# Start-up re-schedule: early TX/TR transposes, first gate matmuls, rhs quantisation on GpSimd, and the chunk 4–5 layernorm and quantise steps moved into or within the first slots of the main loop

A Trainium2 kernel in raw Bass for eight cores, reviewed for correctness before it was run.

## The reference

~~~python
import numpy as np
import jax
import jax.numpy as jnp
def _softmax(x, axis=-1):
    return jax.nn.softmax(x, axis=axis)
def _gelu(x):
    return jax.nn.gelu(x, approximate=True)
def _silu(x):
    return jax.nn.silu(x)
def _sigmoid(x):
    return jax.nn.sigmoid(x)
def _layernorm(x, axis=-1, eps=1e-5):
    m = jnp.mean(x, axis=axis, keepdims=True)
    v = jnp.var(x, axis=axis, keepdims=True)
    return (x - m) / jnp.sqrt(v + eps)
def _scatter_add(tgt, idx, src, axis=0):
    return tgt.at[idx].add(src)
def _segment_sum(src, seg, n):
    return jax.ops.segment_sum(src, seg, n)
kernel_name = 'mk_recurrent_d1_jaxref_1024_83c431'
def setup_inputs(seed: int = 0):
    np.random.seed(seed)
    _w = jnp.asarray
    def _L0_attn_setup():
        import jax, jax.numpy as jnp
        import numpy as np
        D_MODEL = 1024
        NHEAD = 16
        HEAD_DIM = D_MODEL // NHEAD
        WINDOW = 128
        BATCH = 2
        SEQ = 4096
        def _sliding_window_attention(q, k, v, window):
            B, H, S, D = q.shape
            W = window
            nc = S // W
            qc = q.reshape(B, H, nc, W, D)
            kb = k.reshape(B, H, nc, W, D)
            vb = v.reshape(B, H, nc, W, D)
            kprev = jnp.pad(kb, ((0, 0), (0, 0), (1, 0), (0, 0), (0, 0)))[:, :, :-1]
            vprev = jnp.pad(vb, ((0, 0), (0, 0), (1, 0), (0, 0), (0, 0)))[:, :, :-1]
            k2 = jnp.concatenate([kprev, kb], axis=3)
            v2 = jnp.concatenate([vprev, vb], axis=3)
            scores = jnp.einsum('bhcid,bhcjd->bhcij', qc, k2) / jnp.sqrt(jnp.asarray(D, dtype=q.dtype))
            i = jnp.arange(W)[:, None]
            j = jnp.arange(2 * W)[None, :]
            band = (j >= i + 1) & (j <= i + W)
            c = jnp.arange(nc)[:, None, None]
            valid = band[None] & ((c > 0) | (j[None] >= W))
            neg_inf = jnp.asarray(-jnp.inf, dtype=scores.dtype)
            scores = jnp.where(valid[None, None], scores, neg_inf)
            attn = jax.nn.softmax(scores, axis=-1)
            out = jnp.einsum('bhcij,bhcjd->bhcid', attn, v2)
            return out.reshape(B, H, S, D)
        key = jax.random.key(seed)
        kx, kq, kk, kv, ko = jax.random.split(key, 5)
        scale = 0.02
        return {'x': jax.random.normal(kx, (BATCH, SEQ, D_MODEL), dtype=jnp.float32), 'Wq': jax.random.normal(kq, (D_MODEL, D_MODEL), dtype=jnp.float32) * scale, 'Wk': jax.random.normal(kk, (D_MODEL, D_MODEL), dtype=jnp.float32) * scale, 'Wv': jax.random.normal(kv, (D_MODEL, D_MODEL), dtype=jnp.float32) * scale, 'Wo': jax.random.normal(ko, (D_MODEL, D_MODEL), dtype=jnp.float32) * scale}
    _L0_attn_in = _L0_attn_setup()
    def _L0_ffn_setup():
        import jax, jax.numpy as jnp
        import numpy as np
        INT8_MAX = 127.0
        def _absmax_scale(x, axes):
            amax = jnp.max(jnp.abs(x), axis=axes, keepdims=True)
            return jnp.maximum(amax, 1e-12) / INT8_MAX
        key = jax.random.key(seed)
        k1, k2 = jax.random.split(key)
        lhs = jax.random.normal(k1, (4, 8192, 1024), dtype=jnp.float32)
        rhs = jax.random.normal(k2, (1024, 1024), dtype=jnp.float32)
        return {'lhs': lhs, 'rhs': rhs}
    _L0_ffn_in = _L0_ffn_setup()
    _d = {
        "L0_attn_x": _L0_attn_in["x"],
        "L0_attn_Wq": _L0_attn_in["Wq"],
        "L0_attn_Wk": _L0_attn_in["Wk"],
        "L0_attn_Wv": _L0_attn_in["Wv"],
        "L0_attn_Wo": _L0_attn_in["Wo"],
        "L0_ffn_rhs": _L0_ffn_in["rhs"],
    }
    _x0 = _d["L0_attn_x"]
    _d["L0_attn_x"] = jax.random.normal(jax.random.fold_in(jax.random.key(seed), 1), (16, 2048, 1024), dtype=_x0.dtype)
    del _x0
    return _d
def reference(L0_attn_x, L0_attn_Wq, L0_attn_Wk, L0_attn_Wv, L0_attn_Wo, L0_ffn_rhs):
    def _L0_attn_ref(x, Wq, Wk, Wv, Wo):
        import jax, jax.numpy as jnp
        import numpy as np
        D_MODEL = 1024
        NHEAD = 16
        HEAD_DIM = D_MODEL // NHEAD
        WINDOW = 128
        BATCH = 2
        SEQ = 4096
        def _sliding_window_attention(q, k, v, window):
            B, H, S, D = q.shape
            W = window
            nc = S // W
            qc = q.reshape(B, H, nc, W, D)
            kb = k.reshape(B, H, nc, W, D)
            vb = v.reshape(B, H, nc, W, D)
            kprev = jnp.pad(kb, ((0, 0), (0, 0), (1, 0), (0, 0), (0, 0)))[:, :, :-1]
            vprev = jnp.pad(vb, ((0, 0), (0, 0), (1, 0), (0, 0), (0, 0)))[:, :, :-1]
            k2 = jnp.concatenate([kprev, kb], axis=3)
            v2 = jnp.concatenate([vprev, vb], axis=3)
            scores = jnp.einsum('bhcid,bhcjd->bhcij', qc, k2) / jnp.sqrt(jnp.asarray(D, dtype=q.dtype))
            i = jnp.arange(W)[:, None]
            j = jnp.arange(2 * W)[None, :]
            band = (j >= i + 1) & (j <= i + W)
            c = jnp.arange(nc)[:, None, None]
            valid = band[None] & ((c > 0) | (j[None] >= W))
            neg_inf = jnp.asarray(-jnp.inf, dtype=scores.dtype)
            scores = jnp.where(valid[None, None], scores, neg_inf)
            attn = jax.nn.softmax(scores, axis=-1)
            out = jnp.einsum('bhcij,bhcjd->bhcid', attn, v2)
            return out.reshape(B, H, S, D)
        B, S, E = x.shape
        q = (x @ Wq.T).reshape(B, S, NHEAD, HEAD_DIM).transpose(0, 2, 1, 3)
        k = (x @ Wk.T).reshape(B, S, NHEAD, HEAD_DIM).transpose(0, 2, 1, 3)
        v = (x @ Wv.T).reshape(B, S, NHEAD, HEAD_DIM).transpose(0, 2, 1, 3)
        attn_out = _sliding_window_attention(q, k, v, WINDOW)
        attn_out = attn_out.transpose(0, 2, 1, 3).reshape(B, S, E)
        return attn_out @ Wo.T
    def _L0_ffn_ref(lhs, rhs):
        import jax, jax.numpy as jnp
        import numpy as np
        INT8_MAX = 127.0
        def _absmax_scale(x, axes):
            amax = jnp.max(jnp.abs(x), axis=axes, keepdims=True)
            return jnp.maximum(amax, 1e-12) / INT8_MAX
        lhs_scale = _absmax_scale(lhs, (2,))
        rhs_scale = _absmax_scale(rhs, (0,))
        q_lhs = jnp.clip(jnp.round(lhs / lhs_scale), -INT8_MAX, INT8_MAX).astype(jnp.int8)
        q_rhs = jnp.clip(jnp.round(rhs / rhs_scale), -INT8_MAX, INT8_MAX).astype(jnp.int8)
        acc = jax.lax.dot_general(q_lhs, q_rhs, (((2,), (0,)), ((), ())), preferred_element_type=jnp.int32)
        return acc.astype(jnp.float32) * lhs_scale * rhs_scale
    x = L0_attn_x
    xn = _layernorm(x, axis=-1)
    s = _L0_attn_ref(xn, L0_attn_Wq, L0_attn_Wk, L0_attn_Wv, L0_attn_Wo)
    g = _silu(_L0_ffn_ref(xn, L0_ffn_rhs))
    x = x + s * g
    return x
~~~

## The kernel before

This version passed the check below.

~~~python
import numpy as np
import ml_dtypes
import concourse.bass as bass
import concourse.mybir as mybir
from concourse.bass_utils import run_bass_kernel_spmd
from contextlib import ExitStack
F32 = mybir.dt.float32
BF16 = mybir.dt.bfloat16
AF = mybir.ActivationFunctionType
ALU = mybir.AluOpType
AX = mybir.AxisListType
MAGIC = 12582912.0
NC = 32
NSEQ = 16
D = 1024
VW = 16 * 65
XS, XR, QLR, VR, NSM = 4, 3, 6, 6, 6
MEAN, VAR, VE, Y0, YT, RSTD, AMAX, MX, LSH, REC, SQN, BNS = 0, 1, 2, 3, 4, 5, 6, 7, 8, 9, 10, 12
SMW = 24
C_MAGIC, C_NHALF, C_RST, C_RAM, C_RSC, C_RS = 144, 146, 148, 156, 164, 176
NPRE, NTL = 6, 4
class Tokens:
    def __init__(self, named=None):
        self.count = {}
        self.named = named if named is not None else {}
        self.emit = named is not None
    def add(self, sem, n, tag):
        c = self.count.get(sem, 0) + n
        self.count[sem] = c
        if tag is not None:
            self.named[(sem, tag)] = c
def halves(k, *idx):
    return [(k, i, h) for i in idx for h in range(2)]
def slot_gaps(c):
    s = c // 2
    x = [("KQ"[c % 2 == 0], s + 1, g) for g in range(4)]
    v, f, o = halves("V", c + 2), halves("F", c), halves("O", c - 1)
    if c == 0:
        return [halves("TX", 4, 5), halves("V", 4)[:1], halves("V", 4)[1:], []]
    if c == 1:
        v, f1 = halves("V", 5), [("F", i, 1) for i in range(2)]
        return [halves("TR", 4, 5), v[:1] + halves("TR", 6, 7), v[1:] + [("RS", 0, 1)] + f1[:1], f1[1:]]
    if c == 2:
        o0 = halves("O", 0)
        return [x[:2], x[2:] + o0[:1], o0[1:] + o[:1], o[1:] + f]
    if c == 3:
        return [x[:2], x[2:], f[:1], f[1:] + o]
    if c == NC - 2:
        return [f[:1], f[1:], o[:1], o[1:]]
    if c == NC - 1:
        return [f[:1], f[1:], o[:1] + [("TA", c, 0)], o[1:] + [("TA", c, 1)]]
    return [x[:2], x[2:] + v[:1], v[1:] + f[:1], f[1:] + o]
def pe_order():
    one = lambda gs: [("G", [g], range(8)) for g in gs]
    ks = lambda k, s: [(k, s, g) for g in range(4)]
    q0, q1, k0, k1 = ks("Q", 0), ks("Q", 1), ks("K", 0), ks("K", 1)
    v0, v1 = halves("V", 0, 1), halves("V", 2, 3)
    each = lambda gs, steps: [("G", [g], steps) for g in gs]
    out = one(halves("TX", 0, 1)) + [("G", q0, range(4))] + one(halves("TX", 2)) + [("G", q0, range(4, 5))]
    out += one(halves("TX", 3)) + [("G", q1, range(5)), ("G", q0, range(5, 6)), ("G", q1, range(5, 6))]
    out += each(q0 + q1, range(6, 8))
    out += [("G", k0, range(4)), ("G", k1, range(4))] + each(k0 + k1, range(4, 8))
    out += one(halves("TL", 0, 1))
    out += [("G", v0, range(4)), ("G", v1, range(4))] + each(v0 + v1, range(4, 8))
    out += one(halves("TL", 2, 3) + halves("TR", 0, 1, 2, 3) + [("RS", 0, 0), ("F", 0, 0), ("F", 1, 0)])
    for c in range(NC):
        for b, gap in enumerate(slot_gaps(c)):
            out.append(("S", c, b))
            if b:
                out.append(("A", c, b - 1))
            elif c:
                out.append(("A", c - 1, 3))
            out += one(gap)
    last = halves("O", NC - 1)
    out += [("A", NC - 1, 3)] + one([("TA", NC - 1, 2)])
    out += [("G", [g], range(6)) for g in last] + one([("TA", NC - 1, 3)])
    out += [("G", [g], range(6, 8)) for g in last]
    return out
def evacuator(g):
    k, i, h = g
    if k in ("TX", "TL", "TR"):
        return "av"[h == 0]
    if k in ("Q", "K"):
        return "av"[i == 1]
    return "v" if k in "FO" else "a"
def build():
    nc = bass.Bass("TRN2", target_bir_lowering=False)
    dram = lambda n, shp, dt, k="ExternalInput": nc.dram_tensor(n, shp, dt, kind=k).ap()
    x_h = dram("x", [NC * 128, D], F32)
    w_hs = [dram(n, [D, D], F32) for n in ("wqt", "wkt", "wvt", "wot")]
    rhst_h = dram("rhst", [D, D], F32)
    mask_h = dram("mask", [128, 256], BF16)
    ident_h = dram("ident", [128, 128], BF16)
    y_h = dram("y", [NC * 128, D], F32, "ExternalOutput")
    order = pe_order()
    groups = list(dict.fromkeys(g for o in order if o[0] == "G" for g in o[1]))
    early = halves("TX", 2, 3) + [("Q", 1, g) for g in range(4)] + [("K", 1, g) for g in range(4)]
    early += halves("V", 2, 3) + halves("TL", 2, 3) + halves("TR", 0, 1, 2, 3) + [("RS", 0, 0)]
    bank, before = {}, {}
    for r, gs in enumerate(([g for g in groups if g not in early], early)):
        for i, g in enumerate(gs):
            bank[g] = 4 * r + i % 4
            if i >= 4:
                before[g] = gs[i - 4]
    with ExitStack() as es:
        sb = lambda n, cols, dt: es.enter_context(nc.sbuf_tensor(n, [128, cols], dt))
        wq, wk, wv, wo = [sb(n, 8192, BF16) for n in ("wq", "wk", "wv", "wo")]
        qrhs = sb("qrhs", 8192, BF16)
        xs = [sb(f"xs{i}", 1024, F32) for i in range(XS)]
        xr = [sb(f"xr{i}", 1024, F32) for i in range(XR)]
        xnr = [sb(f"xnr{i}", 1024, BF16) for i in range(2)]
        qlr = [sb(f"qlr{i}", 1024, BF16) for i in range(2)]
        xnt = [sb(f"xnt{i}", 2048, BF16) for i in range(2)]
        qlt = [sb(f"qlt{i}", 1024, BF16) for i in range(QLR)]
        qt = [sb(f"qt{i}", 2048, BF16) for i in range(2)]
        kt = [sb(f"kt{i}", 2048, BF16) for i in range(2)]
        vv = [sb(f"vv{i}", VW, BF16) for i in range(VR)]
        ee = [sb(f"ee{i}", 1024, BF16) for i in range(4)]
        ao = [sb(f"ao{i}", 1024, BF16) for i in range(2)]
        aot = [sb(f"aot{i}", 1024, BF16) for i in range(2)]
        zb, tb = sb("zz", 1024, F32), sb("tt", 1024, F32)
        zz, tt = [[t[:, h * 512:(h + 1) * 512] for h in range(2)] for t in (zb, tb)]
        gg = [sb(f"gg{i}", 1024, F32) for i in range(2)]
        rsb = sb("rsb", 1024, F32)
        mask = sb("mask_s", 256, BF16)
        ones = sb("ones_s", 128, F32)
        ident = sb("ident_s", 128, BF16)
        sm = sb("sm", 192, F32)
        ps = lambda n, cols: es.enter_context(nc.psum_tensor(n, [128, cols], F32))
        pj = [ps(f"pj{i}", 512) for i in range(4)]
        psc = ps("psc", 1024)
        pav = [ps(f"pav{i}", 512) for i in range(2)]
        banks = [p[:] for p in pj + pav] + [psc[:, 0:512], psc[:, 512:1024]]
        names = ["t", "a", "v", "p", "lm", "li", "stl"]
        names += [f"w{w}{k}" for w in "qkvo" for k in range(8)]
        names += [f"lx{i}" for i in range(XS)] + [f"lr{i}" for i in range(XR)] + [f"st{i}" for i in range(XR)]
        names += [f"{n}{i}" for n in ("txn", "tql", "tao") for i in range(2)]
        names += [f"rh{i}" for i in range(7)]
        S = {n: es.enter_context(nc.semaphore("s_" + n)) for n in names}
        nc.const_aps.register(F32, MAGIC, sm[:, C_MAGIC:C_MAGIC + 1])
        block = es.enter_context(nc.Block())
        tok = [Tokens()]
        def op(fn, sem=None, tag=None, n=1):
            if tok[0].emit:
                i = fn()
                if sem is not None:
                    i.then_inc(S[sem], n)
            if sem is not None:
                tok[0].add(sem, n, tag)
        def need(eng, sem, tag):
            if tok[0].emit:
                eng.wait_ge(S[sem], tok[0].named[(sem, tag)])
        def landed(eng, sem, nth):
            if tok[0].emit:
                eng.wait_ge(S[sem], 16 * (nth + 1))
        def own(eng, sem):
            if tok[0].emit:
                eng.wait_ge(S[sem], tok[0].count[sem])
        def col(c, k, n=1):
            b = (c % NSM) * SMW + k
            return sm[:, b:b + n]
        def view(t, off, *dims):
            return bass.AP(t, off, [[t.shape[1], 128]] + [list(d) for d in dims])
        stage = [gg[0], gg[1], zb, tb, xr[0], xr[1], xr[2], tb]
        rst_bf = [aot[0], aot[1], ao[0], ao[1]] + aot * 2
        def emptied(eng, g):
            need(eng, evacuator(g), ("ev",) + g)
        def load_x(sync, c):
            if c >= XS:
                need(sync, "v", ("ql", c - XS))
            op(lambda: sync.dma_start(xs[c % XS][:], x_h[c * 128:(c + 1) * 128, :]), f"lx{c % XS}", c, 16)
        def load_xr(sync, c):
            if c >= XR:
                landed(sync, f"st{c % XR}", c // XR - 1)
            elif c < 3:
                need(sync, "p", ("rcast", 7))
            op(lambda: sync.dma_start(xr[c % XR][:], x_h[c * 128:(c + 1) * 128, :]), f"lr{c % XR}", c, 16)
        def t_xn(sync, c):
            need(sync, "v", ("xn", c))
            sp = c // 2 - 2
            need(sync, "t", ("V", 2 * sp + 1, 1))
            need(sync, "t", ("K", sp, 3))
            o = view(xnt[(c // 2) % 2], (c % 2) * 128, (256, 8), (1, 128))
            op(lambda: sync.dma_start_transpose(o, view(xnr[c % 2], 0, (128, 8), (1, 128))), f"txn{c % 2}", c, 16)
        def t_ql(sync, c):
            need(sync, "v", ("ql", c))
            if c >= QLR:
                need(sync, "t", ("F", c - QLR, 1))
            op(lambda: sync.dma_start_transpose(view(qlt[c % QLR], 0, (128, 8), (1, 128)),
                                                view(qlr[c % 2], 0, (128, 8), (1, 128))), f"tql{c % 2}", c, 16)
        def t_ao(sync, c):
            need(sync, "v", ("norm", c, 3))
            need(sync, "t", ("O", c - 2, 1) if c >= 2 else ("TR", 6 + c, 1))
            op(lambda: sync.dma_start_transpose(view(aot[c % 2], 0, (128, 8), (1, 128)),
                                                view(ao[c % 2], 0, (128, 8), (1, 128))), f"tao{c % 2}", c, 16)
        def store(sync, c):
            need(sync, "p", ("add", c, 1))
            op(lambda: sync.dma_start(y_h[c * 128:(c + 1) * 128, :], xr[c % XR][:]), f"st{c % XR}", c, 16)
        def store_last(sync):
            c = NC - 1
            for h, sem in enumerate((f"st{c % XR}", "stl")):
                need(sync, "pv"[h], ("add", c, h))
                op(lambda h=h: sync.dma_start(y_h[c * 128:(c + 1) * 128, h * 512:(h + 1) * 512],
                                              xr[c % XR][:, h * 512:(h + 1) * 512]), sem, c, 16)
        def load_rh(sync, i):
            if i == 7:
                need(sync, "p", ("rcast", 3))
            op(lambda: sync.dma_start(stage[i][:], rhst_h[i * 128:(i + 1) * 128, :]), f"rh{i % 7}", i, 16)
        def emit_sync(sync):
            for c in range(4):
                load_x(sync, c)
            landed(sync, "wk4", 0)
            for i in range(4):
                load_rh(sync, i)
            landed(sync, "wv2", 0)
            load_x(sync, 4)
            load_x(sync, 5)
            landed(sync, "wv6", 0)
            for i in range(4, 8):
                load_rh(sync, i)
            load_x(sync, 6)
            for c in range(NC):
                if c:
                    t_ao(sync, c - 1)
                if 2 <= c < NC - 5:
                    load_x(sync, c + 5)
                if c:
                    load_xr(sync, c - 1)
                if c >= 2:
                    store(sync, c - 2)
                if 2 <= c < NC - 4:
                    t_xn(sync, c + 4)
                if c < NC - 4:
                    t_ql(sync, c + 4)
            load_xr(sync, NC - 1)
            store(sync, NC - 2)
            store_last(sync)
            for i in range(XR):
                landed(sync, f"st{i}", (NC - 1 - i) // XR)
            landed(sync, "stl", 0)
        def bn(v, c):
            landed(v, f"lx{c % XS}", c // XS)
            for h in range(2):
                op(lambda h=h: v.bn_stats(col(c, BNS + 6 * h, 6), xs[c % XS][:, h * 512:(h + 1) * 512]), "v")
            own(v, "v")
            op(lambda: v.bn_aggr(col(c, MEAN, 2), col(c, BNS, 12)), "v", ("bn", c))
        def ev_t(eng, g):
            k, i, h = g
            need(eng, "t", g)
            if k == "TX":
                if i >= 4:
                    need(eng, "t", ("V", 2 * (i // 2 - 2) + 1, 1))
                dst = view(xnt[(i // 2) % 2], (i % 2) * 128 + h * 1024, (256, 4), (1, 128))
            elif k == "TL":
                dst = view(qlt[i % QLR], h * 512, (128, 4), (1, 128))
            elif k == "TR":
                dst = view(qrhs, i * 128 + h * 4096, (1024, 4), (1, 128))
            else:
                dst = view(aot[i % 2], h * 256, (128, 2), (1, 128))
            n = 256 if k == "TA" else 512
            src = banks[bank[g]][:, 0:n // 2].bitcast(BF16).rearrange("p (k t) -> p k t", t=128)
            if evacuator(g) == "v":
                op(lambda: eng.tensor_copy(dst, src), "v", ("ev",) + g)
            else:
                op(lambda: eng.copy(dst, src), "a", ("ev",) + g)
        def xn(v, c):
            need(v, "p", ("rstd", c if c >= NPRE else c - c % 2))
            if 2 <= c < NPRE + 2:
                need(v, "t", ("TX", c - 2, 1))
            elif c >= 2:
                landed(v, f"txn{c % 2}", (c - 2 - NPRE) // 2)
            op(lambda: v.tensor_scalar(xnr[c % 2][:], xs[c % XS][:], col(c, MEAN), col(c, RSTD),
                                       ALU.subtract, ALU.mult), "v", ("xn", c))
        def amax(v, c):
            need(v, "a", ("cen", c))
            op(lambda: v.reduce_max(col(c, AMAX), xs[c % XS][:], AX.X, apply_absolute_value=True), "v")
            need(v, "p", ("rstd", c if c >= NPRE else c - c % 2))
            own(v, "v")
            op(lambda: v.tensor_scalar(col(c, MX), col(c, AMAX), col(c, RSTD), 1e-12, ALU.mult, ALU.max), "v")
            own(v, "v")
            op(lambda: v.reciprocal(col(c, REC), col(c, MX)), "v")
            op(lambda: v.tensor_scalar_mul(col(c, LSH), col(c, MX), 0.5 / 127.0), "v", ("lsh", c))
            own(v, "v")
            op(lambda: v.tensor_scalar(col(c, SQN), col(c, REC), -127.0, col(c, RSTD), ALU.mult, ALU.mult),
               "v", ("sq", c))
        def ql(v, c):
            need(v, "a", ("qp", c))
            if 2 <= c < NTL + 2:
                need(v, "t", ("TL", c - 2, 1))
            elif c >= 2:
                landed(v, f"tql{c % 2}", (c - 2 - NTL) // 2)
            op(lambda: v.tensor_scalar(qlr[c % 2][:], xs[c % XS][:], -MAGIC, None, ALU.add), "v", ("ql", c))
        def msk(v, c, b):
            need(v, "a", ("exp", c, b))
            if c == 0 and b == 0:
                landed(v, "lm", 0)
            e = ee[b]
            if c % NSEQ:
                a = view(e, 0, (256, 4), (1, 256))
                m = view(mask, 0, (0, 4), (1, 256))
            else:
                a = view(e, 128, (256, 4), (1, 128))
                m = view(mask, 128, (0, 4), (1, 128))
            op(lambda: v.tensor_tensor(a, a, m, ALU.mult), "v", ("mask", c, b))
        def norm(v, c, b):
            need(v, "t", ("A", c, b))
            if b == 0:
                if c >= 2:
                    landed(v, f"tao{c % 2}", c // 2 - 1)
            p = pav[b % 2]
            rc = sm[:, C_RS + 4 * (b % 2):C_RS + 4 * (b % 2) + 4]
            op(lambda: v.reciprocal(rc, view(p, 64, (66, 4))), "v")
            own(v, "v")
            op(lambda: v.tensor_tensor(view(ao[c % 2], b * 256, (64, 4), (1, 64)), view(p, 0, (66, 4), (1, 64)),
                                       bass.AP(sm, C_RS + 4 * (b % 2), [[192, 128], [1, 4], [0, 64]]), ALU.mult),
               "v", ("norm", c, b))
        def zev(v, c, h):
            need(v, "t", ("F", c, h))
            if c == 0:
                emptied(v, ("RS", 0, h))
                need(v, "p", ("rcast", 3))
            else:
                need(v, "v", ("g", c - 1, h))
            op(lambda: v.scalar_tensor_tensor(zz[h], banks[bank["F", c, h]], col(c, LSH),
                                              rsb[:, h * 512:(h + 1) * 512], ALU.mult, ALU.mult),
               "v", ("ev", "F", c, h))
        def gate(v, c, h):
            need(v, "a", ("tanh", c, h))
            g = gg[c % 2][:, h * 512:(h + 1) * 512]
            op(lambda: v.scalar_tensor_tensor(g, g, 1.0, zz[h], ALU.add, ALU.mult), "v", ("g", c, h))
        def t1(v, c, h):
            need(v, "t", ("O", c, h))
            need(v, "v", ("g", c, h))
            need(v, "p", ("add", c - 1, h) if c else ("rcast", 7))
            op(lambda: v.tensor_tensor(tt[h], banks[bank["O", c, h]], gg[c % 2][:, h * 512:(h + 1) * 512],
                                       ALU.mult), "v", ("ev", "O", c, h))
        def add_last(v):
            c = NC - 1
            landed(v, f"lr{c % XR}", c // XR)
            own(v, "v")
            r = xr[c % XR][:, 512:1024]
            op(lambda: v.tensor_tensor(r, tt[1], r, ALU.add), "v", ("add", c, 1))
        def rabs(v, i):
            landed(v, f"rh{i % 7}", i // 7)
            op(lambda: v.reduce_max(sm[:, C_RAM + i:C_RAM + i + 1], stage[i][:], AX.X,
                                    apply_absolute_value=True), "v")
        def rscale(v, i):
            ram, rsc, rst = [sm[:, o + i:o + i + 2] for o in (C_RAM, C_RSC, C_RST)]
            own(v, "v")
            op(lambda: v.tensor_scalar(ram, ram, 1e-12, None, ALU.max), "v")
            own(v, "v")
            op(lambda: v.reciprocal(rsc, ram), "v")
            op(lambda: v.tensor_scalar_mul(rst, ram, 1.0 / 127.0), "v")
            own(v, "v")
            op(lambda: v.tensor_scalar_mul(rsc, rsc, 127.0), "v", ("rsc", i))
        def rdiag(v, h):
            need(v, "v", ("rsc", 4 * h + 2))
            if h == 0:
                landed(v, "li", 0)
            op(lambda: v.tensor_tensor(view(rsb, h * 512, (128, 4), (1, 128)), view(ident, 0, (0, 4), (1, 128)),
                                       bass.AP(sm, C_RST + 4 * h, [[192, 128], [1, 4], [0, 128]]), ALU.mult),
               "v", ("rdiag", h))
        def evac_v(v, g):
            k, i, h = g
            if k in ("Q", "K"):
                need(v, "t", g)
                dst = (qt if k == "Q" else kt)[i % 2]
                op(lambda: v.tensor_copy(dst[:, h * 512:(h + 1) * 512], banks[bank[g]]), "v", ("ev",) + g)
            elif k == "F":
                zev(v, i, h)
            elif k == "O":
                t1(v, i, h)
            elif evacuator(g) == "v":
                ev_t(v, g)
        def emit_vector(v):
            op(lambda: v.memset(sm[:, C_MAGIC:C_MAGIC + 1], MAGIC), "v")
            op(lambda: v.memset(sm[:, C_NHALF:C_NHALF + 1], -0.5), "v", ("const", 0))
            op(lambda: v.memset(ones[:], 1.0), "v", ("const", 1))
            for i in range(VR):
                op(lambda i=i: v.memset(view(vv[i], 64, (65, 16)), 1.0), "v", ("ones", i))
            bn(v, 0)
            bn(v, 1)
            bn(v, 2)
            xn(v, 0)
            xn(v, 1)
            evac_v(v, ("TX", 0, 0))
            bn(v, 3)
            evac_v(v, ("TX", 1, 0))
            amax(v, 0)
            xn(v, 2)
            xn(v, 3)
            evac_v(v, ("TX", 2, 0))
            ql(v, 0)
            amax(v, 1)
            evac_v(v, ("TX", 3, 0))
            ql(v, 1)
            amax(v, 2)
            amax(v, 3)
            for g in range(4):
                evac_v(v, ("Q", 1, g))
            rabs(v, 0)
            rabs(v, 1)
            rscale(v, 0)
            evac_v(v, ("K", 1, 0))
            evac_v(v, ("K", 1, 1))
            rabs(v, 2)
            evac_v(v, ("K", 1, 2))
            evac_v(v, ("K", 1, 3))
            evac_v(v, ("TL", 0, 0))
            evac_v(v, ("TL", 1, 0))
            ql(v, 2)
            ql(v, 3)
            rabs(v, 3)
            rscale(v, 2)
            rdiag(v, 0)
            bn(v, 4)
            bn(v, 5)
            evac_v(v, ("TL", 2, 0))
            evac_v(v, ("TL", 3, 0))
            for i in range(4):
                evac_v(v, ("TR", i, 0))
            xn(v, 4)
            xn(v, 5)
            rabs(v, 4)
            zev(v, 0, 0)
            rabs(v, 5)
            rscale(v, 4)
            gate(v, 0, 0)
            zev(v, 1, 0)
            rabs(v, 6)
            gate(v, 1, 0)
            extra = {(0, 1): [(rabs, 7), (rscale, 6)], (0, 2): [(rdiag, 1)], (0, 3): [(amax, 4)], (1, 1): [(ql, 4)],
                     (1, 2): [(amax, 5)], (2, 0): [(ql, 5)]}
            held, gates = None, []
            for c in range(NC):
                ln = 2 <= c < NC - 4
                for b, gap in enumerate(slot_gaps(c)):
                    if held:
                        evac_v(v, held)
                        if held[0] == "F":
                            gates.append(held[1:])
                        held = None
                    if b:
                        norm(v, c, b - 1)
                    elif c:
                        norm(v, c - 1, 3)
                    msk(v, c, b)
                    if ln and b == 0:
                        bn(v, c + 4)
                    for g in gates:
                        gate(v, *g)
                    gates = []
                    for f, i in extra.get((c, b), []):
                        f(v, i)
                    if ln and b == 1:
                        xn(v, c + 4)
                        amax(v, c + 4)
                    if ln and b == 2:
                        ql(v, c + 4)
                    todo = [g for g in gap if evacuator(g) == "v"]
                    if b == 3 and todo:
                        held = todo.pop()
                    for g in todo:
                        evac_v(v, g)
                        if g[0] == "F":
                            gates.append(g[1:])
            evac_v(v, held)
            norm(v, NC - 1, 3)
            t1(v, NC - 1, 0)
            t1(v, NC - 1, 1)
            add_last(v)
        def cen(a, c):
            need(a, "v", ("bn", c))
            need(a, "v", ("xn", c))
            op(lambda: a.activation(xs[c % XS][:], xs[c % XS][:], AF.Identity, scale=-1.0, bias=col(c, MEAN)),
               "a", ("cen", c))
        def qp(a, c):
            need(a, "v", ("sq", c))
            op(lambda: a.activation(xs[c % XS][:], xs[c % XS][:], AF.Copy, scale=col(c, SQN), bias=MAGIC),
               "a", ("qp", c))
        def rq(a, i):
            need(a, "v", ("rsc", i - i % 2))
            st = stage[i]
            op(lambda: a.activation(st[:], st[:], AF.Copy, scale=sm[:, C_RSC + i:C_RSC + i + 1], bias=MAGIC),
               "a", ("rq", i))
        def ev_qk(a, k, s, g):
            need(a, "t", (k, s, g))
            dst = (qt if k == "Q" else kt)[s % 2]
            op(lambda: a.copy(dst[:, g * 512:(g + 1) * 512], banks[bank[k, s, g]]), "a", ("ev", k, s, g))
        def ev_v(a, c, h):
            need(a, "t", ("V", c, h))
            if h == 0 and c < VR:
                need(a, "v", ("ones", c))
            op(lambda: a.copy(view(vv[c % VR], h * 8 * 65, (65, 8), (1, 64)),
                              banks[bank["V", c, h]].rearrange("p (n d) -> p n d", d=64)), "a", ("ev", "V", c, h))
        def ex(a, c, b):
            need(a, "t", ("S", c, b))
            if c:
                need(a, "t", ("A", c - 1, b))
            if c % NSEQ:
                o, i = ee[b][:], psc[:]
            else:
                o, i = view(ee[b], 128, (256, 4), (1, 128)), view(psc, 128, (256, 4), (1, 128))
            op(lambda: a.activation(o, i, AF.Exp, scale=0.125), "a", ("exp", c, b))
        def th(a, c, h):
            need(a, "v", ("ev", "F", c, h))
            if c >= 2:
                need(a, "v", ("ev", "O", c - 2, h))
            op(lambda: a.activation(gg[c % 2][:, h * 512:(h + 1) * 512], zz[h][:], AF.Tanh), "a", ("tanh", c, h))
        def evac_a(a, g):
            k, i, h = g
            if k in ("Q", "K"):
                ev_qk(a, *g)
            elif k == "V":
                ev_v(a, i, h)
            elif k == "RS":
                need(a, "t", g)
                op(lambda: a.copy(rsb[:, h * 512:(h + 1) * 512], banks[bank[g]]), "a", ("ev",) + g)
            elif evacuator(g) == "a":
                ev_t(a, g)
        def emit_scalar(a):
            op(lambda: a.dma_start(ident[:], ident_h[:]), "li", 0, 16)
            op(lambda: a.dma_start(mask[:], mask_h[:]), "lm", 0, 16)
            op(lambda: a.preload_act_table(AF.Exp))
            need(a, "v", ("const", 0))
            evac_a(a, ("TX", 0, 1))
            cen(a, 0)
            evac_a(a, ("TX", 1, 1))
            cen(a, 1)
            qp(a, 0)
            evac_a(a, ("TX", 2, 1))
            cen(a, 2)
            evac_a(a, ("TX", 3, 1))
            cen(a, 3)
            qp(a, 1)
            for g in range(4):
                ev_qk(a, "Q", 0, g)
            qp(a, 2)
            qp(a, 3)
            for g in range(4):
                ev_qk(a, "K", 0, g)
            rq(a, 0)
            rq(a, 1)
            evac_a(a, ("TL", 0, 1))
            evac_a(a, ("TL", 1, 1))
            rq(a, 2)
            rq(a, 3)
            for g in halves("V", 0, 1, 2, 3):
                evac_a(a, g)
            for g in halves("TL", 2, 3) + halves("TR", 0, 1, 2, 3) + [("RS", 0, 0)]:
                evac_a(a, g)
            cen(a, 4)
            cen(a, 5)
            rq(a, 4)
            th(a, 0, 0)
            rq(a, 5)
            th(a, 1, 0)
            extra = {(0, 1): [(rq, 6)], (0, 2): [(rq, 7)], (1, 0): [(qp, 4)], (1, 3): [(qp, 5)]}
            tanhs = []
            for c in range(NC):
                ln = 2 <= c < NC - 4
                for b, gap in enumerate(slot_gaps(c)):
                    ex(a, c, b)
                    for g in tanhs:
                        th(a, *g)
                    if ln and b == 1:
                        cen(a, c + 4)
                    if ln and b == 2:
                        qp(a, c + 4)
                    for f, i in extra.get((c, b), []):
                        f(a, i)
                    for g in gap:
                        evac_a(a, g)
                    tanhs = [g[1:] for g in gap if g[0] == "F"]
            for b in (2, 3):
                evac_a(a, ("TA", NC - 1, b))
        def group_steps(t, g):
            k, i, j = g
            p = banks[bank[g]]
            if k == "RS":
                yield [lambda: t.matmul(p, ones[:], rsb[:, j * 512:(j + 1) * 512], start=True, stop=True)]
            elif k[0] == "T":
                src = {"TX": xnr, "TL": qlr, "TA": ao}.get(k)
                src, n = (src[i % 2], 4 if k != "TA" else 2) if src else (rst_bf[i], 4)
                o = p[:, 0:n * 64].bitcast(BF16)
                yield [(lambda m=m: t.transpose(o[:, m * 128:(m + 1) * 128],
                                                src[:, (j * n + m) * 128:(j * n + m + 1) * 128], ident[:]))
                       for m in range(n)]
            elif k in "QK":
                w = wq if k == "Q" else wk
                for kc in range(8):
                    yield [(lambda kc=kc, m=m: t.matmul(
                        p[:, m * 256:(m + 1) * 256],
                        w[:, kc * 1024 + (2 * j + m) * 128:kc * 1024 + (2 * j + m + 1) * 128],
                        xnt[i % 2][:, kc * 256:(kc + 1) * 256],
                        start=(kc == 0 and m == 0), stop=(kc == 7), skip_group_check=True)) for m in range(2)]
            else:
                src, off, step, w = {"V": (xnt[(i // 2) % 2], (i % 2) * 128, 256, wv), "F": (qlt[i % QLR], 0, 128, qrhs),
                                     "O": (aot[i % 2], 0, 128, wo)}[k]
                for kc in range(8):
                    yield [lambda kc=kc: t.matmul(p[:], src[:, off + kc * step:off + kc * step + 128],
                                                  w[:, kc * 1024 + j * 512:kc * 1024 + (j + 1) * 512],
                                                  start=(kc == 0), stop=(kc == 7))]
        def pe_ready(t, g):
            k, i, j = g
            if g in before:
                emptied(t, before[g])
            if k == "TX" and j == 0:
                if i == 0:
                    landed(t, "li", 0)
                need(t, "v", ("xn", i))
            if k == "TL" and j == 0:
                need(t, "v", ("ql", i))
            if k == "TR" and j == 0:
                need(t, "p", ("rcast", i))
            if k == "RS":
                need(t, "v", ("rdiag", j))
            if k == "TA":
                need(t, "v", ("norm", i, j))
            chunks = [2 * i, 2 * i + 1] if k in "QK" else [i] if k == "V" else []
            for c in chunks if j == 0 else []:
                if c < NPRE:
                    for h in range(2):
                        emptied(t, ("TX", c, h))
                else:
                    landed(t, f"txn{c % 2}", (c - NPRE) // 2)
            if k == "F":
                if j == 0 and i >= NTL:
                    landed(t, f"tql{i % 2}", (i - NTL) // 2)
                for h in range(2):
                    if j == 0 and i < NTL:
                        emptied(t, ("TL", i, h))
                    if i == 0:
                        emptied(t, ("TR", 4 * j + 3, h))
            if k == "O" and j == 0:
                if i == NC - 1:
                    emptied(t, ("TA", i, 2))
                else:
                    landed(t, f"tao{i % 2}", i // 2)
                if i == 0:
                    for kc in range(8):
                        landed(t, f"wo{kc}", 0)
        def pe_groups(t, gs, ks):
            w = gs[0][0].lower()
            arriving = gs[0][1] < (4 if w == "v" else 2) and w in "qkv"
            steps = [list(group_steps(t, g)) for g in gs]
            for kc in ks:
                if arriving:
                    landed(t, f"w{w}{kc}", 0)
                for g, st in zip(gs, steps):
                    if kc >= len(st):
                        continue
                    if kc == 0:
                        pe_ready(t, g)
                    elif kc == 6 and g == ("O", NC - 1, 0):
                        emptied(t, ("TA", NC - 1, 3))
                    for n, f in enumerate(st[kc]):
                        last = kc == len(st) - 1 and n == len(st[kc]) - 1
                        op(f, "t" if last else None, g)
        def pe_scores(t, c, b):
            if b:
                need(t, "a", ("exp", c, b - 1))
            elif c:
                need(t, "a", ("exp", c - 1, 3))
            else:
                for g in early[-4:]:
                    emptied(t, g)
            if b == 0 and c % 2 == 0:
                for k in "QK":
                    emptied(t, (k, c // 2, 3))
            s, o = c // 2, (c % 2) * 128
            todo = []
            for m in (2 * b, 2 * b + 1):
                for part in range(2):
                    if part == 0 and c % NSEQ == 0:
                        continue
                    kk, ko = (kt[s % 2], o) if part else ((kt[s % 2], 0) if c % 2 else (kt[(s + 1) % 2], 128))
                    for r in range(2):
                        rows = slice(r * 64, r * 64 + 64)
                        q0 = r * 512 + (m % 2) * 256 + part * 128
                        todo.append(lambda m=m, kk=kk, ko=ko, rows=rows, q0=q0: t.matmul(
                            psc[:, q0:q0 + 128], kk[rows, m * 256 + ko:m * 256 + ko + 128],
                            qt[s % 2][rows, m * 256 + o:m * 256 + o + 128], start=True, stop=True))
            for n, f in enumerate(todo):
                op(f, "t" if n == len(todo) - 1 else None, ("S", c, b))
        def pe_av(t, c, b):
            need(t, "v", ("mask", c, b))
            if b >= 2:
                need(t, "v", ("norm", c, b - 2))
            elif c:
                need(t, "v", ("norm", c - 1, b + 2))
            if b == 0:
                need(t, "a", ("ev", "V", c, 1))
            e, p = ee[b], pav[b % 2]
            todo = []
            for n in range(4):
                h = 4 * b + n
                e0 = (h % 2) * 512 + (n // 2) * 256
                vc = vv[c % VR][:, h * 65:h * 65 + 65]
                vp = vv[(c - 1) % VR][:, h * 65:h * 65 + 65]
                out = p[:, n * 66:n * 66 + 65]
                both = c % NSEQ != 0
                if both:
                    todo.append(lambda out=out, e0=e0, vp=vp: t.matmul(out, e[:, e0:e0 + 128], vp,
                                                                      start=True, stop=False))
                todo.append(lambda out=out, e0=e0, vc=vc, both=both: t.matmul(
                    out, e[:, e0 + 128:e0 + 256], vc, start=not both, stop=True))
            for n, f in enumerate(todo):
                op(f, "t" if n == len(todo) - 1 else None, ("A", c, b))
        def emit_tensor(t):
            for o in order:
                if o[0] == "G":
                    pe_groups(t, o[1], o[2])
                elif o[0] == "S":
                    pe_scores(t, o[1], o[2])
                else:
                    pe_av(t, o[1], o[2])
        def rstd(p, c):
            n = 2 if c < NPRE else 1
            need(p, "v", ("bn", c + n - 1))
            if c == 0:
                need(p, "v", ("const", 0))
            f = lambda k: bass.AP(sm, (c % NSM) * SMW + k, [[192, 128], [SMW, n]])
            nh = bass.AP(sm, C_NHALF, [[192, 128], [0, n]])
            op(lambda: p.tensor_scalar(f(VE), f(VAR), 1e-5, 1.0, ALU.add, ALU.mult), "p")
            own(p, "p")
            op(lambda: p.tensor_tensor(f(Y0), f(VE), nh, ALU.pow), "p")
            own(p, "p")
            op(lambda: p.tensor_tensor(f(YT), f(Y0), f(VE), ALU.mult), "p")
            own(p, "p")
            op(lambda: p.tensor_tensor(f(YT), f(YT), f(Y0), ALU.mult), "p")
            own(p, "p")
            op(lambda: p.tensor_scalar(f(YT), f(YT), -0.5, 1.5, ALU.mult, ALU.add), "p")
            own(p, "p")
            op(lambda: p.tensor_tensor(f(RSTD), f(YT), f(Y0), ALU.mult), "p", ("rstd", c))
        def add(p, c, h):
            need(p, "v", ("ev", "O", c, h))
            if h == 0:
                landed(p, f"lr{c % XR}", c // XR)
            r = xr[c % XR][:, h * 512:(h + 1) * 512]
            op(lambda: p.tensor_tensor(r, tt[h], r, ALU.add), "p", ("add", c, h))
        def rcast(p, i):
            need(p, "a", ("rq", i))
            if i >= 4:
                need(p, "t", ("TR", i - (4 if i < 6 else 2), 1))
            op(lambda: p.tensor_scalar(rst_bf[i][:], stage[i][:], -MAGIC, 1.0, ALU.add, ALU.mult),
               "p", ("rcast", i))
        def load_w(p, w, rows):
            t, src = (wq, wk, wv, wo)[w], w_hs[w]
            for kc in rows:
                op(lambda kc=kc: p.dma_start(t[:, kc * 1024:(kc + 1) * 1024], src[kc * 128:(kc + 1) * 128, :]),
                   f"w{'qkvo'[w]}{kc}", 0, 16)
        def emit_gpsimd(p):
            load_w(p, 0, range(2))
            need(p, "v", ("bn", 0))
            load_w(p, 0, range(2, 4))
            rstd(p, 0)
            load_w(p, 0, range(4, 8))
            rstd(p, 2)
            load_w(p, 1, range(8))
            landed(p, "rh1", 0)
            load_w(p, 2, range(4))
            rcast(p, 0)
            rcast(p, 1)
            load_w(p, 2, range(4, 8))
            rcast(p, 2)
            rcast(p, 3)
            rstd(p, 4)
            landed(p, "rh6", 0)
            load_w(p, 3, range(8))
            for i in range(4, 8):
                rcast(p, i)
            held = None
            for c in range(2, NC):
                for b, gap in enumerate(slot_gaps(c)):
                    todo = [held] if held else []
                    held = None
                    for g in gap:
                        if g[0] == "O":
                            todo.append(g)
                    if b == 3 and gap[-1] == todo[-1]:
                        held = todo.pop()
                    if b == 0 and c < NC - 4:
                        for g in todo:
                            add(p, *g[1:])
                        rstd(p, c + 4)
                        todo = []
                    for g in todo:
                        add(p, *g[1:])
            if held:
                add(p, *held[1:])
            add(p, NC - 1, 0)
        programs = [emit_sync, emit_vector, emit_scalar, emit_tensor, emit_gpsimd]
        for f in programs:
            f(None)
        tok[0] = Tokens(tok[0].named)
        @block.sync
        def _(sync):
            emit_sync(sync)
        @block.vector
        def _(vector):
            emit_vector(vector)
        @block.scalar
        def _(scalar):
            emit_scalar(scalar)
        @block.tensor
        def _(tensor):
            emit_tensor(tensor)
        @block.gpsimd
        def _(gpsimd):
            emit_gpsimd(gpsimd)
    return nc
_NC_CACHE = [None]
def kernel(L0_attn_x, L0_attn_Wq, L0_attn_Wk, L0_attn_Wv, L0_attn_Wo, L0_ffn_rhs):
    x = np.ascontiguousarray(np.asarray(L0_attn_x, dtype=np.float32)).reshape(8, NC * 128, D)
    tr = lambda w: np.ascontiguousarray(np.asarray(w, dtype=np.float32).T)
    bf = ml_dtypes.bfloat16
    jj = np.arange(128)[:, None]
    ii = np.arange(128)[None, :]
    shared = {
        "wqt": tr(L0_attn_Wq), "wkt": tr(L0_attn_Wk), "wvt": tr(L0_attn_Wv), "wot": tr(L0_attn_Wo),
        "rhst": tr(L0_ffn_rhs),
        "mask": np.concatenate([jj > ii, jj <= ii], axis=1).astype(bf),
        "ident": np.eye(128).astype(bf),
    }
    if _NC_CACHE[0] is None:
        _NC_CACHE[0] = build()
    in_maps = [{"x": x[i], **shared} for i in range(8)]
    res = run_bass_kernel_spmd(_NC_CACHE[0], in_maps, core_ids=list(range(8)))
    out = np.stack([np.asarray(r["y"]) for r in res.results], axis=0)
    return out.reshape(16, 2048, 1024).astype(np.float32)
~~~

## The change

The change shortens the prologue so that the attention pipeline starts sooner. F(0,0) and F(1,0), bn/xn of chunks 4 and 5, and `rabs` 4 to 6 and `rscale` 4 of the rhs work move out of the serial start-up into the gaps of chunk 0; amax/ql of chunks 4 and 5 move to later gaps, in chunks 1 to 3. Late TX and TR evacuations go to ScalarE, rounding of rhs rows 4 to 7 goes to GpSimd (`rq_p`), and the weight loads are re-spaced. The quantised transposes of chunks 4 and 5 are issued by SyncE in trips 2 and 3, to match the later `ql`.

~~~diff
--- before.py
+++ after.py
@@ -35,12 +35,12 @@
     s = c // 2
     x = [("KQ"[c % 2 == 0], s + 1, g) for g in range(4)]
     v, f, o = halves("V", c + 2), halves("F", c), halves("O", c - 1)
     if c == 0:
-        return [halves("TX", 4, 5), halves("V", 4)[:1], halves("V", 4)[1:], []]
+        return [[("F", 0, 0)], [("F", 1, 0)] + halves("TR", 4), halves("TR", 5), halves("TX", 4, 5)]
     if c == 1:
-        v, f1 = halves("V", 5), [("F", i, 1) for i in range(2)]
-        return [halves("TR", 4, 5), v[:1] + halves("TR", 6, 7), v[1:] + [("RS", 0, 1)] + f1[:1], f1[1:]]
+        v4, v5 = [[g] for g in halves("V", 4)], [[g] for g in halves("V", 5)]
+        return [v4[0] + halves("TR", 6, 7), v4[1] + [("RS", 0, 1)], v5[0] + [("F", 0, 1)], v5[1] + [("F", 1, 1)]]
     if c == 2:
         o0 = halves("O", 0)
         return [x[:2], x[2:] + o0[:1], o0[1:] + o[:1], o[1:] + f]
     if c == 3:
@@ -55,15 +55,14 @@
     ks = lambda k, s: [(k, s, g) for g in range(4)]
     q0, q1, k0, k1 = ks("Q", 0), ks("Q", 1), ks("K", 0), ks("K", 1)
     v0, v1 = halves("V", 0, 1), halves("V", 2, 3)
     each = lambda gs, steps: [("G", [g], steps) for g in gs]
-    out = one(halves("TX", 0, 1)) + [("G", q0, range(4))] + one(halves("TX", 2)) + [("G", q0, range(4, 5))]
-    out += one(halves("TX", 3)) + [("G", q1, range(5)), ("G", q0, range(5, 6)), ("G", q1, range(5, 6))]
+    out = one(halves("TX", 0, 1)) + [("G", q0, range(6))] + one(halves("TX", 2, 3)) + [("G", q1, range(6))]
     out += each(q0 + q1, range(6, 8))
     out += [("G", k0, range(4)), ("G", k1, range(4))] + each(k0 + k1, range(4, 8))
     out += one(halves("TL", 0, 1))
     out += [("G", v0, range(4)), ("G", v1, range(4))] + each(v0 + v1, range(4, 8))
-    out += one(halves("TL", 2, 3) + halves("TR", 0, 1, 2, 3) + [("RS", 0, 0), ("F", 0, 0), ("F", 1, 0)])
+    out += one(halves("TL", 2, 3) + halves("TR", 0, 1, 2, 3) + [("RS", 0, 0)])
     for c in range(NC):
         for b, gap in enumerate(slot_gaps(c)):
             out.append(("S", c, b))
             if b:
@@ -77,8 +76,10 @@
     out += [("G", [g], range(6, 8)) for g in last]
     return out
 def evacuator(g):
     k, i, h = g
+    if k in ("TX", "TR") and i >= 4:
+        return "a"
     if k in ("TX", "TL", "TR"):
         return "av"[h == 0]
     if k in ("Q", "K"):
         return "av"[i == 1]
@@ -211,12 +212,11 @@
                 load_x(sync, c)
             landed(sync, "wk4", 0)
             for i in range(4):
                 load_rh(sync, i)
-            landed(sync, "wv2", 0)
+            landed(sync, "wv6", 0)
             load_x(sync, 4)
             load_x(sync, 5)
-            landed(sync, "wv6", 0)
             for i in range(4, 8):
                 load_rh(sync, i)
             load_x(sync, 6)
             for c in range(NC):
@@ -229,9 +229,11 @@
                 if c >= 2:
                     store(sync, c - 2)
                 if 2 <= c < NC - 4:
                     t_xn(sync, c + 4)
-                if c < NC - 4:
+                if 2 <= c < NC - 4:
+                    if c < 4:
+                        t_ql(sync, c + 2)
                     t_ql(sync, c + 4)
             load_xr(sync, NC - 1)
             store(sync, NC - 2)
             store_last(sync)
@@ -383,10 +385,10 @@
             bn(v, 2)
             xn(v, 0)
             xn(v, 1)
             evac_v(v, ("TX", 0, 0))
+            evac_v(v, ("TX", 1, 0))
             bn(v, 3)
-            evac_v(v, ("TX", 1, 0))
             amax(v, 0)
             xn(v, 2)
             xn(v, 3)
             evac_v(v, ("TX", 2, 0))
@@ -412,26 +414,15 @@
             ql(v, 3)
             rabs(v, 3)
             rscale(v, 2)
             rdiag(v, 0)
-            bn(v, 4)
-            bn(v, 5)
             evac_v(v, ("TL", 2, 0))
             evac_v(v, ("TL", 3, 0))
             for i in range(4):
                 evac_v(v, ("TR", i, 0))
-            xn(v, 4)
-            xn(v, 5)
-            rabs(v, 4)
-            zev(v, 0, 0)
-            rabs(v, 5)
-            rscale(v, 4)
-            gate(v, 0, 0)
-            zev(v, 1, 0)
-            rabs(v, 6)
-            gate(v, 1, 0)
-            extra = {(0, 1): [(rabs, 7), (rscale, 6)], (0, 2): [(rdiag, 1)], (0, 3): [(amax, 4)], (1, 1): [(ql, 4)],
-                     (1, 2): [(amax, 5)], (2, 0): [(ql, 5)]}
+            extra = {(0, 0): [(bn, 4), (bn, 5), (rabs, 4), (rabs, 5), (rscale, 4)], (0, 1): [(rabs, 6)], (0, 2): [(xn, 4), (xn, 5)],
+                     (0, 3): [(rabs, 7), (rscale, 6)], (1, 0): [(rdiag, 1)], (1, 2): [(amax, 4)],
+                     (2, 0): [(ql, 4)], (2, 2): [(amax, 5)], (3, 0): [(ql, 5)]}
             held, gates = None, []
             for c in range(NC):
                 ln = 2 <= c < NC - 4
                 for b, gap in enumerate(slot_gaps(c)):
@@ -548,15 +539,10 @@
             for g in halves("V", 0, 1, 2, 3):
                 evac_a(a, g)
             for g in halves("TL", 2, 3) + halves("TR", 0, 1, 2, 3) + [("RS", 0, 0)]:
                 evac_a(a, g)
-            cen(a, 4)
-            cen(a, 5)
-            rq(a, 4)
-            th(a, 0, 0)
-            rq(a, 5)
-            th(a, 1, 0)
-            extra = {(0, 1): [(rq, 6)], (0, 2): [(rq, 7)], (1, 0): [(qp, 4)], (1, 3): [(qp, 5)]}
+            extra = {(1, 0): [(cen, 4)], (1, 2): [(cen, 5)],
+                     (1, 3): [(qp, 4)], (2, 3): [(qp, 5)]}
             tanhs = []
             for c in range(NC):
                 ln = 2 <= c < NC - 4
                 for b, gap in enumerate(slot_gaps(c)):
@@ -738,10 +724,18 @@
             if h == 0:
                 landed(p, f"lr{c % XR}", c // XR)
             r = xr[c % XR][:, h * 512:(h + 1) * 512]
             op(lambda: p.tensor_tensor(r, tt[h], r, ALU.add), "p", ("add", c, h))
+        def rq_p(p, i):
+            need(p, "v", ("rsc", i - i % 2))
+            st = stage[i]
+            op(lambda: p.tensor_scalar(st[:], st[:], sm[:, C_RSC + i:C_RSC + i + 1], MAGIC, ALU.mult, ALU.add),
+               "p", ("rq", i))
         def rcast(p, i):
-            need(p, "a", ("rq", i))
+            if i < 4:
+                need(p, "a", ("rq", i))
+            else:
+                own(p, "p")
             if i >= 4:
                 need(p, "t", ("TR", i - (4 if i < 6 else 2), 1))
             op(lambda: p.tensor_scalar(rst_bf[i][:], stage[i][:], -MAGIC, 1.0, ALU.add, ALU.mult),
                "p", ("rcast", i))
@@ -750,26 +744,28 @@
             for kc in rows:
                 op(lambda kc=kc: p.dma_start(t[:, kc * 1024:(kc + 1) * 1024], src[kc * 128:(kc + 1) * 128, :]),
                    f"w{'qkvo'[w]}{kc}", 0, 16)
         def emit_gpsimd(p):
+            need(p, "v", ("bn", 0))
             load_w(p, 0, range(2))
-            need(p, "v", ("bn", 0))
-            load_w(p, 0, range(2, 4))
             rstd(p, 0)
-            load_w(p, 0, range(4, 8))
+            load_w(p, 0, range(2, 6))
             rstd(p, 2)
+            load_w(p, 0, range(6, 8))
             load_w(p, 1, range(8))
             landed(p, "rh1", 0)
-            load_w(p, 2, range(4))
-            rcast(p, 0)
-            rcast(p, 1)
-            load_w(p, 2, range(4, 8))
-            rcast(p, 2)
-            rcast(p, 3)
+            load_w(p, 2, range(8))
+            for i in range(4):
+                rcast(p, i)
+            landed(p, "rh4", 0)
+            load_w(p, 3, range(2))
+            for i in (4, 5):
+                rq_p(p, i)
+                rcast(p, i)
             rstd(p, 4)
-            landed(p, "rh6", 0)
-            load_w(p, 3, range(8))
-            for i in range(4, 8):
+            load_w(p, 3, range(2, 8))
+            for i in (6, 7):
+                rq_p(p, i)
                 rcast(p, i)
             held = None
             for c in range(2, NC):
                 for b, gap in enumerate(slot_gaps(c)):
~~~

## The check

The check is the build for the chip, then a run in the instruction-level simulator with its race detector on. The run must end, and the outputs must be finite and agree with the reference within bounds. The ways it can end:

A. it passes
B. a data race: two accesses to the same memory (SBUF, PSUM or DRAM) that nothing orders, a PSUM bank conflict among them
C. a semaphore race: a wait that different increments can meet, or an increment or clear that is not ordered with a wait and can change what the wait sees
D. deadlock or hang: instructions wait on each other for ever, whether the build finds the cycle, the simulator stops, or the run times out
E. NaN or inf turns up in an output or on the way
F. wrong values: finite, but they differ from the reference by more than the check allows
G. a read of memory that was never written or still holds another tile's data, or an access out of bounds
H. the build refuses the kernel: no space, an operand or instruction that the hardware rules do not allow, or a check of the builder such as low-precision accumulation
I. the chip stops the program with an error

## The review, before the run

**Prologue order.** GpSimd issues wq0–5 before `rstd(p, 2)`, so Q0's `range(6)` can finish. `rstd(p, 2)` needs bn 3, which now follows the TX(1,0) evacuation. That evacuation needs only xn 1 and rstd 0. No cycle.

**PSUM banks.** Non-early groups after V(1,1) rotate F00, F10, TR40, TR41, TR50, TR51, TX40… over banks 0–3. Each waits on `before[g]` in PE order. The early list still follows PE order, and RS(0,0) is its 29th entry, on bank 4. `early[-4:]` therefore still covers banks 5, 6, 7 and 4 before S(0,0). Safe.

**Evacuator change.** `evacuator` feeds both the emitter and `emptied`, so late TX/TR waits name semaphore `a` consistently. F(0,1) waits on TR(7,0) and TR(7,1), and ScalarE evacuates TR 4–7 in order. Safe.

**Rhs staging.** `rq_p` waits for `("rsc", i - i % 2)`, which follows `rabs` on VectorE. `rcast` then uses `own(p, "p")` for the in-place read-after-write. `load_xr` for c<3 waits for rcast 7. aot reuse is held by TR(i-4), TR(i-2) and TR(6+c). Safe.

**Statistics columns.** Chunk 6 reuses slot 0. LSH of chunk 0 is last read by zev(0,1) in gap (1,2), before bn(6) at (2,0), and the `own(v, "v")` waits in bn(6) and amax(6) cover that read before amax(6) rewrites LSH at (2,1). Safe.

**qlr ring against the SyncE queue: least trust.** qlr has two buffers. For c ≥ 6, `ql` waits `landed(v, f"tql{c % 2}", (c - 2 - NTL) // 2)`. For chunk 6 that is tql0 ≥ 16, the completion of `t_ql(4)`.

Before the change SyncE issued `t_ql(4)` in trip 0, ahead of any store. Now trip 2 runs in this order:

1. `t_ao(1)`
2. `load_x(7)`
3. `load_xr(1)`
4. `store(sync, 0)`
5. `t_xn(6)`
6. `t_ql(4)`, from `if c < 4: t_ql(sync, c + 2)`
7. `t_ql(6)`

`store(0)` waits `need(sync, "p", ("add", c, 1))`, so it needs add(0,1). GpSimd's add(0,1) waits `need(p, "v", ("ev", "O", c, h))`, so it needs t1(0,1) on VectorE.

`slot_gaps(2)` is `[x[:2], x[2:] + o0[:1], o0[1:] + o[:1], ...]`, which puts O(0,1) in gap b=2. Inside slot (2,2), VectorE runs norm(2,1), msk(2,2), extra `amax 5`, then `if ln and b == 2: ql(v, c + 4)`, which is ql(6). Only after that does it reach the `todo` loop with t1(0,1).

The loop closes:

- VectorE at ql(6) waits for tql0 = 16, but tql0 is 0.
- SyncE, which must issue `t_ql(4)`, is parked at store(0) waiting for add(0,1).
- GpSimd waits for VectorE's t1(0,1), which sits behind ql(6).

No other instruction increments tql0 before `t_ql(4)`, and each queue is in order, so timing cannot break the cycle. In steady state it does not arise: ql(c+4) depends on `t_ql(c+2)`, issued two trips earlier.

**Does anything stop it sooner?** The slots up to (2,1) were traced:

- qp 4 at (1,3) follows amax 4 at (1,2).
- ql 4 at (2,0) follows qp 4.
- cen 6 and xn 6 are ordered.
- O(0,0) has tao0 and wo.
- TX 4/5 at (0,3) follow xn 4/5 at (0,2), which follow rstd 4.

All engines reach trip 2, and no unordered access turned up on the way. Operand forms of `rq_p` (pointer scalar plus immediate) match existing uses on VectorE.

**Numerics.** Multiply, add MAGIC and then subtract on GpSimd is the same rounding scheme in fp32. At most it could shift a tie.

Chances: A 2%, B 2%, C 1%, D 92%, E 0.5%, F 0.5%, G 0.5%, H 1%, I 0.5%.

Forecast: D.

## The result

The version deadlocked.

~~~text
DeadlockException: Deadlock detected!
simulate(): machine quiescent with 5 timeline(s) still parked — deadlock:
  core 0 I-10830: parked on SemWait { wait: SyncWait { sync_type: semaphore, id: 102, ant_name: Some("s_v"), wait_mode: sem_ge_imm, wait_value: Some(165), wait_reg: None }, receive_overhead_ns: 8 }
  core 0 I-2877: parked on SemWait { wait: SyncWait { sync_type: semaphore, id: 100, ant_name: Some("s_t"), wait_mode: sem_ge_imm, wait_value: Some(104), wait_reg: None }, receive_overhead_ns: 4 }
  core 0 I-4940: parked on SemWait { wait: SyncWait { sync_type: semaphore, id: 102, ant_name: Some("s_v"), wait_mode: sem_ge_imm, wait_value: Some(165), wait_reg: None }, receive_overhead_ns: 12 }
  core 0 I-79: parked on SemWait { wait: SyncWait { sync_type: semaphore, id: 103, ant_name: Some("s_p"), wait_mode: sem_ge_imm, wait_value: Some(38), wait_reg: None }, receive_overhead_ns: 0 }
  core 0 I-858: parked on SemWait { wait: SyncWait { sync_type: semaphore, id: 151, ant_name: Some("s_tql0"), wait_mode: sem_ge_imm, wait_value: Some(16), wait_reg: None }, receive_overhead_ns: 11 }
  Core 0: DVE waits for SP, SP waits for PL, PL waits for DVE.
  Core 0: DVE is stuck at I-858 (EventSemaphore, just before kernel.py:294): s_tql0 (Sem151) is 0 and must be >= 16. SP I-86 (DmaTransposeAnt, kernel.py:190) would add 16, but comes 7 instructions after I-79, where SP is stuck; 13 more instructions would add to it.
  Core 0: SP is stuck at I-79 (EventSemaphore, just before kernel.py:199): s_p (Sem103) is 37 and must be >= 38. PL I-10831 (TensorTensor, kernel.py:727) would add 1, but comes 1 instruction after I-10830, where PL is stuck; 211 more instructions would add to it.
  Core 0: PL is stuck at I-10830 (EventSemaphore, just before kernel.py:727): s_v (Sem102) is 163 and must be >= 165. DVE I-859 (TensorScalarPtr, kernel.py:294) would add 1, but comes 1 instruction after I-858, where DVE is stuck; 788 more instructions would add to it.
  Core 0: ACT is stuck at I-2877 (EventSemaphore, just before kernel.py:495): s_t (Sem100) is 102 and must be >= 104. PE I-4948 (Matmult, kernel.py:587) would add 1, but comes 8 instructions after I-4940, where PE is stuck; 515 more instructions would add to it.
  Core 0: PE is stuck at I-4940 (EventSemaphore, just before kernel.py:587): s_v (Sem102) is 163 and must be >= 165. DVE I-859 (TensorScalarPtr, kernel.py:294) would add 1, but comes 1 instruction after I-858, where DVE is stuck; 788 more instructions would add to it.
~~~

## The repair

A later version passed the same check. Against the failing version:

~~~diff
--- before.py
+++ after.py
@@ -226,14 +226,16 @@
                     load_x(sync, c + 5)
                 if c:
                     load_xr(sync, c - 1)
-                if c >= 2:
+                if c in (2, 3):
+                    t_ql(sync, c + 2)
+                elif c >= 4:
                     store(sync, c - 2)
                 if 2 <= c < NC - 4:
                     t_xn(sync, c + 4)
                 if 2 <= c < NC - 4:
-                    if c < 4:
-                        t_ql(sync, c + 2)
                     t_ql(sync, c + 4)
+                if c in (2, 3):
+                    store(sync, c - 2)
             load_xr(sync, NC - 1)
             store(sync, NC - 2)
             store_last(sync)
~~~

## Which parts matter

Each of these was run through the same check:

- only the part of the repair at lines 229 to 229 (from `if c >= 2:`) of the failing version: failed with a data race ("RaceCondition: Single-core race (core 0) / WRITE(qlt4) without proper synchronization with prior op WRITE(qlt4) that updates s_tql0 to 16, but this WRITE only waited on s_tql0 >= 0. Both are SDMA packets (numbered per (queue, engine) ring, over the whole run, in the order their producers registered them): prior is packets on HWDGE queue of SP (qSPDynamicHW) engines 0,1,2,3,4,5,6,7,8,9,10,11,12,13,14,15 (#20 on engine 0); current is packets on HWDGE queue of SP (qSPDynamicHW) engines 0,1,2,3,4,5,6,7,8,9,10,11,12,13,14,15 (#22 on engine 0): the two DMAs sp")
- only the part of the repair at lines 234 to 237 (from `if c < 4:`) of the failing version: deadlocked, as before

## Why

**Cause.** The change moved SyncE's `t_ql(4)` from trip 0 to trip 2 and placed it behind `store(sync, 0)`. Three in-order queues then block one another. In code order:

- **VectorE**, slot (2,2): `if ln and b == 2: ql(v, c + 4)`, that is `ql(6)`, then the `todo` loop with `t1(0,1)`.
- **SyncE**, trip 2: `t_ao(1)`, `load_x(7)`, `load_xr(1)`, `store(0)`, `t_xn(6)`, `t_ql(4)`, `t_ql(6)`.
- **GpSimd**, c = 2: `rstd(6)`, `add(0,0)`, `add(0,1)`.

`ql(6)` waits `landed(v, f"tql{c % 2}", (c - 2 - NTL) // 2)`, which is `s_tql0` ≥ 16, the completion of `t_ql(4)`. `t_ql(4)` stands behind `store(0)`, which waits for `add(0,1)`. `add(0,1)` waits for `("ev", "O", 0, 1)`, the increment made by `t1(0,1)`, and `t1(0,1)` stands behind `ql(6)`.

**The numbers in the message.**

- `s_p`: `rstd(0)` and `rstd(2)` give 12, `rcast` 0–3 give 16, and two `rq_p`/`rcast` pairs give 20. `rstd(4)` gives 26, the other two pairs 30, `rstd(6)` 36, `add(0,0)` 37 and `add(0,1)` 38. SP wants 38 and has 37.
- `s_v`: it stands at 163. `ql(6)` would make it 164 and `t1(0,1)` 165, which is what PL wants.
- SP: I-79 is the wait of `store(0)` and I-80 its DMA. `t_xn(6)` takes I-81 to I-84 (three waits and the DMA). I-85 and I-86 are the wait and transpose of `t_ql(4)`, "7 instructions after I-79".

PE and ACT are victims. By `before`, F(2,1) reuses the bank of O(0,1), so PE also wants 165. The eight matmuls of F(2,1) would make `s_t` 103. The next signal is S(3,0) at 104, which ACT's `ex(3,0)` wants.

The version before issued `t_ql(4)` in trip 0, ahead of every store, so this cycle did not exist there.

**The repair.** In trips 2 and 3 it issues `t_ql(c + 2)` in the store's old place and puts the store after `t_xn` and `t_ql(c + 4)`. `t_ql(4)` itself then waits for `ql(4)` from slot (2,0), and the waits still ahead of it in SyncE's queue do not need `ql(6)`. `s_tql0` reaches 16, `ql(6)` runs, `t1(0,1)` and `add(0,1)` follow, and `store(0)` goes out. No wait is dropped, so this is a cure.

**The parts.**

- The part at line 229 alone leaves the old `t_ql(c + 2)` in place. `qlt4` is therefore written twice with nothing ordering the two writes, which is the reported race. It also drops stores 0 and 1. The run stopped at the race, so it does not show whether everything after it would finish.
- The part at 234–237 alone removes `t_ql(4)` and `t_ql(5)` altogether and leaves the old `store(0)` in front, so it deadlocked as before.

Each part is half of a move, and only both together passed.

**Not settled.** The runs do not separate raising `t_ql(4)` from lowering `store(0)`. By reading, either order that puts `t_ql(4)` ahead of `store(0)` breaks the cycle (not run). By reading, trip 3 needed no change for this cycle: `t1(1,1)` runs in slot (2,3), ahead of `ql(7)` in (3,2), so `store(1)` does not depend on `t_ql(5)` (not run). `rq_p`, the new evacuators, the weight order and the moved F groups take no part in the cycle; the repair leaves them untouched and passes.

## On a chip

Yes, it would hang there too: three in-order instruction streams wait on semaphore values that only instructions behind those waits can raise. The Trainium skill's page "Debugging Trainium Hangs" lists an unsatisfiable set of semaphore waits as a cause of hangs and describes the execute timeout that follows; no chip run is shown.

## The review in hindsight

The review was right, and it named the very cycle the tool reports: DVE on `s_tql0`, SP at `store(0)`, PL behind `t1(0,1)`.

The deciding step was to write out SyncE's trip 2 in order and see that `store(0)` comes before `t_ql(4)`. It then opened VectorE's slot (2,2) and saw that `ql(6)` comes before the `todo` loop with `t1(0,1)`. It also turned the `landed` argument into a number, `s_tql0` ≥ 16, and checked that nothing earlier raises that semaphore.

The comparison with trip 0 of the old version and with the steady state, where `t_ql(c + 2)` is issued two trips before it is needed, showed why only the start-up trips are at risk. Tracing the earlier slots to confirm that every engine reaches trip 2 made the letter safe as the first failure. The tool's counts of 37 against 38 and 163 against 165 agree with that trace.

## What to carry to other kernels

When an instruction moves to a later place in an in-order queue, list every wait that now stands ahead of it, and follow each one through the other engines to see whether it needs the moved instruction's own completion. Do this for the start-up trips by themselves: a ring that is served two trips ahead in steady state may be served in the same trip there. Delete the old call when an issue is moved, since issuing the same DMA twice into one buffer was reported here as a race.
